# A change to a kernel

A Trainium2 kernel in raw Bass. Each change is traced through the code before it is run; then its result is given, and at the end why.

## The inputs

From the reference program:

~~~python
kernel_name = 'mk_conv_preact_d2_conv_nchw16_c7ac28'
_drawn_inputs = setup_inputs
def setup_inputs(seed: int = 0):
    np.random.seed(seed)
    _w = jnp.asarray
    def _rec_inputs():
        import jax
        import jax.numpy as jnp
        _gk = jax.random.key(seed)
        x = -0.000125 + 0.9999 * jax.random.normal(jax.random.fold_in(_gk, 1), (8, 16, 512, 512), jnp.float32)
        return x
    x = _rec_inputs()
    def _L0_conv_setup():
        import jax, jax.numpy as jnp
        import numpy as np
        from jax import lax
        K = 3
        P = 1
        _CONV_PAD = K - 1 - P
        def _rconv(a, w):
            return lax.conv_general_dilated(a, w, window_strides=(1, 1), padding=[(_CONV_PAD, _CONV_PAD), (_CONV_PAD, _CONV_PAD)], dimension_numbers=('NCHW', 'OIHW', 'NCHW'))
        key = jax.random.key(seed)
        k1, k2, k3, k4, k5 = jax.random.split(key, 5)
        N, C_IN, C_OUT, H, W = (8, 16, 16, 512, 512)
        x = jax.random.normal(k1, (N, C_IN, H, W), dtype=jnp.float32)
        scale = 1.0 / np.sqrt(C_IN * K * K)
        w_real = jax.random.normal(k2, (C_IN, C_OUT, K, K), dtype=jnp.float32) * scale
        w_imag = jax.random.normal(k3, (C_IN, C_OUT, K, K), dtype=jnp.float32) * scale
        b_real = jax.random.normal(k4, (C_OUT,), dtype=jnp.float32) * scale
        b_imag = jax.random.normal(k5, (C_OUT,), dtype=jnp.float32) * scale
        return {'x': x, 'w_real': w_real, 'w_imag': w_imag, 'b_real': b_real, 'b_imag': b_imag}
    _L0_conv_all = _L0_conv_setup()
    _L0_conv_in = {k: v for k, v in _L0_conv_all.items() if k in ('w_real', 'w_imag', 'b_real', 'b_imag', )}
    del _L0_conv_all
    def _L1_conv_setup():
        import jax, jax.numpy as jnp
        import numpy as np
        from jax import lax
        KERNEL_SIZE = 15
        def _mean_filter(x, k):
            B, C, H, W = x.shape
            pad = k // 2
            kh = jnp.ones((1, 1, k, 1), x.dtype) / k
            kw = jnp.ones((1, 1, 1, k), x.dtype) / k
            xr = x.reshape(B * C, 1, H, W)
            y = lax.conv_general_dilated(xr, kh, (1, 1), [(pad, pad), (0, 0)])
            y = lax.conv_general_dilated(y, kw, (1, 1), [(0, 0), (pad, pad)])
            return y.reshape(B, C, H, W)
        key = jax.random.key(seed)
        x = jax.random.normal(key, (8, 16, 512, 512), dtype=jnp.float32)
        return {'x': x}
    _L1_conv_all = _L1_conv_setup()
    _L1_conv_in = {k: v for k, v in _L1_conv_all.items() if k in ()}
    del _L1_conv_all
    return {
        "x": x,
        "L0_conv_w_real": _L0_conv_in["w_real"],
        "L0_conv_w_imag": _L0_conv_in["w_imag"],
        "L0_conv_b_real": _L0_conv_in["b_real"],
        "L0_conv_b_imag": _L0_conv_in["b_imag"],
    }
def setup_inputs(seed=0):
    import zlib
    import numpy as np
    out = dict(_drawn_inputs(seed))
    spreads = {}
    factors = {'L0_conv_b_real': 200.0, 'L0_conv_b_imag': 200.0}
    for name, (base, spread) in spreads.items():
        noise = np.random.default_rng([zlib.crc32(name.encode()), seed]).standard_normal(out[name].shape)
        drawn = base * np.exp(spread * noise) if base else spread * noise
        out[name] = jnp.asarray(drawn.astype(out[name].dtype))
    for name, factor in factors.items():
        out[name] = (out[name] * factor).astype(out[name].dtype)
    return out
~~~

## The kernel

This version passes the check below. Parts that the changes do not touch are left out, as marked.

~~~python
import itertools
from contextlib import ExitStack
import numpy as np
import concourse.bass as bass
from concourse import mybir
F32 = mybir.dt.float32
F16 = mybir.dt.float16
ALU = mybir.AluOpType
ACT = mybir.ActivationFunctionType
P = 128
B, C, H, W = 8, 16, 512, 512
HB = P // C
HL = HB // 2
HP = P // 2
T = H // HB
GROUP = 2 * HB
HALF = W // 2
NZ = 5
HZ = HALF + 8
K = 15
R = K // 2
EPS = 1e-5
CHUNK = 4
# ... lines 24 to 30 stand in the diff
BOX_SCALE = 16.0
PRIMED = 1
ROW_SCALE = 32.0
MAT_SCALE = 2048.0
TAB_SCALE = 65536.0
NS = 3
USES = [len(range(s, T // 2, NS)) for s in range(NS)]
NU = 3 * C
NV = P
# ... lines 40 to 42 left out
GROUP_T = 4
REC = 12 * HP + P
WRAP_SCALE = 4096.0
LOWER = [("base", 0), ("base", 1), ("cosine", 0), ("cosine", 1), ("cosine", 2),
         ("base", 2), ("wrap", 3), ("sine", 0), ("sine", 1), ("sine", 2)]
UPPER = [("base", 0), ("base", 1), ("sine", 0), ("sine", 1), ("sine", 2),
# ... lines 49 to 56 stand in the diff
    hb, c = p // HP * HL + p % HL, p % HP // HL
    h = (hb[:, None] * T + np.arange(T)[None, :])
    eye = np.eye(P)
    prev = np.zeros((P, P))
    nxt = np.zeros((P, P))
    for m in range(P):
        prev[(hb == hb[m] - 1) & (c == c[m]), m] = 1
        nxt[(hb == hb[m] + 1) & (c == c[m]), m] = 1
    def kern(n):
        n = np.asarray(n)
        odd = n % 2 == 1
        return np.where(odd, 2.0 / W / np.tan(np.pi * np.where(odd, n, 1) / W), 0.0)
# ... lines 69 to 99 left out
    trig = np.stack([np.cos(th * h), np.sin(th * h)], 1)
    virt = np.stack([np.ones_like(h) / H, np.cos(th * h) / H, np.sin(th * h) / H, 0.0 * h], 2)
    box = np.abs(np.arange(BAND)[None, :] - R - np.arange(P)[:, None]) <= R
    out = {
        "ident": eye, "prev": prev, "next_": nxt,
        "group_mean": (c[:, None] // 2 == c[None, :] // 2) / GROUP,
        "hilbert16": split(hil * TAB_SCALE)[..., 0:HALF], "hilbert32": hil,
        "cosw": np.broadcast_to(np.cos(th * wsep), (P, *wsep.shape)),
        "to_virtual": tov, "from_virtual": fromv,
        "ident16": eye, "band16": box,
        "stack_virtual": stackv.reshape(NV, P), "wrap_h16": wrap.reshape(T, P, P),
# ... lines 111 to 116 stand in the diff
        "trig_h": trig, "virt_h": virt,
        "hilbert_kernel": np.tile(kern(np.arange(W)), (P, 1)),
    }
    return {k: np.ascontiguousarray(v, dtype=np.float16 if k.endswith("16") else np.float32)
            for k, v in out.items()}
def build(nc, x, w_real, w_imag, b_real, b_imag, tab, bd_dram, out):
    x_v = x.rearrange("b c (s hl t) w -> b s c hl (t w)", s=2, hl=HL)
    out_v = out.rearrange("b c (s hl t) w -> b s c hl (t w)", s=2, hl=HL)
    with ExitStack() as ctx:
        def sb(name, shape, dt=F32):
            return ctx.enter_context(nc.sbuf_tensor(name, shape, dt))
        def sem(name):
            return ctx.enter_context(nc.semaphore(name))
        img = sb("img", [P, T, W])
        tb = {n: sb(n, list(tab[n].shape), tab[n].dtype) for n in TABLES if n not in IN_DRAM}
        vmat = sb("vmat", [NV, 12, NV], F16)
        cosw, sinw = tb["cosw"][:, :, QUARTER:], tb["cosw"][:, :, 0:HALF]
        arena = sb("arena", [P, 16 * W])
        piece = [arena[:, i * W:(i + 1) * W] for i in range(16)]
        gp_flat = [piece[1 + s].bitcast(F16) for s in range(NG)]
        gp = [piece[1 + s].bitcast(F16).rearrange("p (l j) -> p l j", l=2) for s in range(NG)]
# ... lines 138 to 147 stand in the diff
        q_row = [ob[2][:, s, :].rearrange("p (a j) -> p a j", a=2) for s in range(2)]
        stage = [ob_all[:, 0:3 * W].bitcast(F16), ob_all[:, 3 * W:6 * W].bitcast(F16),
                 arena[:, 12 * W:15 * W].bitcast(F16)]
        STAGED = 12 * HP
        GROUPS = T // GROUP_T
        BY_VECTOR = [g for g in range(GROUPS) if g % 4 == 3]
        STORES = [len(range(s, GROUPS, len(stage))) for s in range(len(stage))]
        assert GROUP_T * STAGED <= 6 * W
        vbase, vrow, vterm = q_row[0], q_row[1], term_row[0]
        hv = [sb(f"hv{l}", [NV, 2, HZ], F16) for l in range(2)]
        bd_all = sb("bd_all", [P, RB, REC], F16)
# ... lines 159 to 166 stand in the diff
        g32 = [piece[0], g32_more[:]]
        xT_more = sb("xT_more", [P, W])
        xT = [row.bitcast(F16).rearrange("p (k m) -> p k m", k=8) for row in (piece[9], xT_more[:])]
        wrap_row = sb("wrap_row", [P, W], F16)
        wrap_high = sb("wrap_high", [P, W], F16)
        block_mat = sb("block_mat", [P, 9, P])
        kappa = sb("kappa", [P, 3, T, 2])
        bias_c = sb("bias_c", [P, 2, T, 2])
        known = sb("known", [P, T, 2])
        half_row = sb("half_row", [P, NG, 2])
# ... lines 177 to 184 stand in the diff
        sc = sb("sc", [P, 28])
        h_odd = ctx.enter_context(nc.psum_tensor("h_odd", [P, W], F32))
        h_ps = ctx.enter_context(nc.psum_tensor("h_ps", [P, 2, W], F32))
        p0_own = [ctx.enter_context(nc.psum_tensor(f"p0_{i}", [P, W], F32)) for i in range(3)]
        p0 = [p0_own[0][:], h_ps[:, 1], p0_own[1][:], p0_own[2][:]]
        p1 = ctx.enter_context(nc.psum_tensor("p1", [P, W], F32))
        p2 = ctx.enter_context(nc.psum_tensor("p2", [P, W], F32))
        uv_ps, c_ps = p0[2], p0[3]
# ... lines 193 to 199 stand in the diff
        loaded = [sem(f"loaded{k}") for k in range(NCH - LAG // CHUNK)]
        loaded_pair = [sem(f"loaded_pair{q}") for q in range(LAG // 2)]
        uvw_ready, uv_summed, rows_counted = sem("uvw_ready"), sem("uv_summed"), sem("rows_counted")
        chain = sem("chain")
        s_mean, s_gmean, s_dev, s_gvar = sem("s_mean"), sem("s_gmean"), sem("s_dev"), sem("s_gvar")
        s_var, s_sd, s_scale, s_vsum, s_vscale = (sem("s_var"), sem("s_sd"), sem("s_scale"),
# ... lines 206 to 226 left out
        p1_ready, p2_ready, p0_ready = sem("p1_ready"), sem("p2_ready"), sem("p0_ready")
        t1_done, t2_done, first_added, q_done, x1_done = (sem("t1_done"), sem("t2_done"), sem("first_added"), sem("q_done"),
                                                      sem("x1_done"))
        x1_counted, half_made, x1_whole, stat_fixed = (sem("x1_counted"), sem("half_made"), sem("x1_whole"),
                                                       sem("stat_fixed"))
        bias_in, bias_added = sem("bias_in"), sem("bias_added")
        base_ready, pool_matrices = sem("base_ready"), sem("pool_matrices")
# ... lines 234 to 243 stand in the diff
        raw = [flat[:, i * 144:(i + 1) * 144].rearrange("p (o a b) -> p o a b", o=C, a=3) for i in range(2)]
        vraw = [flat[:, (2 + i) * 144:(3 + i) * 144].rearrange("p (o a b) -> p o a b", o=C, a=3)
                for i in range(2)]
        aa = flat[:, 576:864].rearrange("p (r f o b) -> p r f o b", r=2, f=3, o=C)
        base = flat[:, 864:1152].rearrange("p (f j o) -> p f j o", f=3, j=6)
        spaced = flat[:, 1152:1152 + 6 * NU].rearrange("p (j m) -> p j m", j=6)
        spaced16 = flat[:, 1440:1440 + 6 * NU].bitcast(F16).rearrange("p (j m) -> p j m", j=12)
        def room(ap, at):
            return ap[:, at:at + T * C].rearrange("p (t o) -> p t o", o=C)
        scratch, scratch_g = room(flat, 2048), room(flat, 4096)
        full = [room(flat, 2048 + T * C), room(ob_all, 0)]
# ... lines 255 to 258 left out
        def wait_rows(engine, b, t):
            if t >= T - LAG:
                engine.wait_ge(loaded_pair[(t - (T - LAG)) // 2], b * 32 + 32)
            elif t % CHUNK == 0:
                engine.wait_ge(loaded[t // CHUNK], b * 32 + 32)
# ... lines 264 to 278 left out
        def _(sp):
            sp.wait_ge(zeroed, 1)
            for i, wr in enumerate((w_real, w_imag)):
                w_flat = wr.rearrange("i o a b -> i (o a b)")
                for k in range(2):
                    sp.dma_start(flat[k * HP:(k + 1) * HP, i * 144:(i + 1) * 144],
                                 w_flat.unsqueeze(1).broadcast_to([C, HL, 144])).then_inc(w_in, 16)
                for k in range(3):
                    sp.dma_start(flat[32 * k:32 * k + C, (2 + i) * 144:(3 + i) * 144], w_flat).then_inc(w_in, 16)
            for i, br in enumerate((b_real, b_imag)):
                sp.dma_start(sc[0:HP:HL, 20 + i:21 + i], br.rearrange("(c o) -> c o", o=1)).then_inc(w_in, 16)
            for n in TABLES:
                if n not in IN_DRAM:
                    sp.dma_start(tb[n][:], tab[n]).then_inc(tab_in, 16)
            def load(b, k):
                for i in range(2):
                    sp.dma_start(img[i * HP:(i + 1) * HP, k * CHUNK:(k + 1) * CHUNK, :].rearrange("p t w -> p (t w)"),
                                 x_v[b, i, :, :, k * CHUNK * W:(k + 1) * CHUNK * W]).then_inc(loaded[k], 16)
            def load_pair(b, t):
                for i in range(2):
                    sp.dma_start(img[i * HP:(i + 1) * HP, t:t + 2, :].rearrange("p t w -> p (t w)"),
                                 x_v[b, i, :, :, t * W:(t + 2) * W]).then_inc(loaded_pair[(t - (T - LAG)) // 2], 16)
            def store(b, j, s):
                sp.wait_ge(row_out, PRIMED + b * T + j * 2 + 2)
                for i in range(2):
                    sp.dma_start(out_v[b, i, :, :, j * (2 * W):(j + 1) * (2 * W)],
                                 ob[s][i * HP:(i + 1) * HP].rearrange("p t w -> p (t w)")).then_inc(stored[s], 16)
# ... lines 306 to 309 left out
            sp.dma_start(bd_dram[:, :, STAGED:REC], tab["wrap_h16"]).then_inc(wrap_stored, 16)
            sp.wait_ge(matrices_made, 2)
            for t in range(T - LAG + CHUNK, T - CHUNK, 2):
                load_pair(0, t)
            sp.wait_ge(vmat_spaced, 1)
            for at in (0, HP):
                for k in range(3):
                    sp.dma_start(vmat[at + k * C:at + (k + 1) * C, :, at:at + NU],
                                 spaced16[32 * k:32 * k + C, :, :]).then_inc(vmat_in, 16)
            for g in range(GROUPS):
                if g == 2:
                    sp.wait_ge(vmat_in, 96)
                    sp.wait_ge(setup_done, 1)
                    for t in range(T - LAG, T - LAG + CHUNK, 2):
                        load_pair(0, t)
                if g in BY_VECTOR:
                    sp.wait_ge(bd_made, BY_VECTOR.index(g) + 1)
                else:
                    sp.wait_ge(bd_made_act, g + 1 - len([v for v in BY_VECTOR if v < g]))
# ... lines 329 to 331 left out
            for s in range(len(stage)):
                sp.wait_ge(bd_stored[s], 16 * STORES[s])
            sp.wait_ge(wrap_stored, 16)
            sp.dma_start(tail, tab["hilbert_kernel"]).then_inc(bias_in, 16)
            def matrices(b):
                def fetch(t, s):
                    sp.dma_start(bd_all[:, s], bd_dram[t]).then_inc(bd_in[s], 16)
                def turn(t, s, first):
                    sp.wait_ge(g_split, b * T + t + (PRIMED + 1))
                    sp.sem_inc(split_seen, 1)
                    if first * NG + s >= 2:
                        sp.wait_ge(h_made, b * T + t + (PRIMED - 1))
                        sp.sem_inc(slot_seen, 1)
                    for i in range(2):
                        sp.dma_start_transpose(xT[s % 2][:, :, (1 - i) * HP:(2 - i) * HP],
                                               gp_flat[s][i * HP:(i + 1) * HP]).then_inc(xt_in[s % 2], 16)
                sp.wait_ge(uv_summed, PRIMED + (b + 1) * NCH)
                for t in range(RB):
                    fetch(t, t)
                for t in range(NG):
                    turn(t, t, 0)
                    if t > RB:
                        sp.wait_ge(p0_ready, b * T + (PRIMED + t - RB))
                        fetch(t - 1, (t - 1) % RB)
                with sp.Fori(1, T // NG) as i:
                    for s in range(NG):
                        turn(i * NG + s, s, 1)
                        sp.wait_ge(p0_ready, b * T + i * NG + (PRIMED + s - RB))
# ... lines 360 to 378 stand in the diff
        def _(pe):
            mm = nc.tensor.matmul
            pe.wait_ge(tab_in, 16 * len(tb))
            def group_mean(n):
                pe.wait_ge(s_mean, n)
                mm(c_ps[:, 16:17], tb["group_mean"][:], sc[:, 0:1], start=True, stop=True).then_inc(s_gmean, 1)
            def group_variance(n):
                pe.wait_ge(s_dev, n)
                mm(c_ps[:, 17:18], tb["group_mean"][:], sc[:, 3:4], start=True, stop=True).then_inc(s_gvar, 1)
            def virtual_scales(b):
                pe.wait_ge(s_scale, b * 2 + 1)
                mm(c_ps[0:NV, 18:20], tb["to_virtual"][:], sc[:, 8:10], start=True, stop=True).then_inc(s_vsum, 1)
# ... lines 391 to 419 left out
            def edge_terms(mat, rows):
                def add(c0, c1, j, z, first, last):
# ... lines 422 to 433 left out
            def sum_part(b, q, part):
                k, r = q * 2 // CHUNK, q * 2 % CHUNK
                if part == 0:
                    wait_rows(pe, b, 2 * q)
                    if r == 0:
                        pe.wait_ge(uvw_ready, b * NCH + k + 1)
                cols = slice(part * HALF, (part + 1) * HALF)
# ... lines 441 to 451 left out
            def front_hilbert(b, i, s, first):
                n = b * T + i * NG + s
                pe.wait_ge(xt_in[s % 2], 32 * (b * (T // 2) + i * (NG // 2) + s // 2 + 1))
                if first * NG + s >= 1:
                    pe.wait_ge(h_split, PRIMED + n - 1)
                hilbert(lambda a: hrow_ps[s % 2][:, a * HALF:(a + 1) * HALF], xT[s % 2], HALF).then_inc(h_made, 1)
            def layer0(b):
# ... lines 459 to 474 left out
                mm(p0[2], tb["stack_virtual"][:], vrow[0:NV, :, :], start=True, stop=True).then_inc(v_stacked, 1)
# ... lines 476 to 478 left out
                def operands(s):
                    def half_terms(bank, j, i3, half, opens, closes):
                        lm, lp = ((0, 0), (0, 1), (1, 0))[i3]
                        rows = slice(half * HP, (half + 1) * HP)
# ... lines 483 to 497 left out
                def late_base(s, steps):
                    half_terms, wrap_terms = operands(s)
                    for i3 in steps:
                        if i3 < 3:
                            half_terms(p0[s % RB], 0, i3, 1, False, False)
                        else:
                            wrap_terms(1, True).then_inc(p0_ready, 1)
                def mix(i, s, first):
# ... lines 506 to 538 left out
                    pe.wait_ge(h_split, PRIMED + n + 1)
                    if first * NG + s >= RB:
                        pe.wait_ge(x1_done, PRIMED + n - (RB - 1))
# ... lines 542 to 544 left out
                    for r in range(10):
                        if r == min(LOWER.index(("cosine", 0)), UPPER.index(("sine", 0))):
                            pe.wait_ge(t1_done, PRIMED + n)
                            pe.wait_ge(t2_done, PRIMED + n)
# ... lines 549 to 575 left out
                for s in range(NG):
                    front(T // NG - 1, s, T // NG - 1)
                    mix(T // NG - 1, s, T // NG - 1)
                pe.wait_ge(p0_half, (b + 1) * T)
                pe.sem_inc(mix_step, 1)
                late_base(NG - 1, range(4))
# ... lines 582 to 628 stand in the diff
                if follow:
                    sum_part(b + 1, (T - LAG) // 2 - 1, 1)
                    for k in range((T - LAG) // CHUNK, NCH):
                        sum_rows(b + 1, k)
                    input_statistics(b + 1)
            for k in range(NCH):
                if k == NCH - SCRATCH // CHUNK:
# ... lines 636 to 645 left out
        def _(act):
            def copy(out_, in_):
                return nc.scalar.activation(out_, in_, ACT.Identity)
# ... lines 649 to 651 left out
            act.wait_ge(tab_in, 16 * len(tb))
            for k, (engine, j) in enumerate(CASTS):
                nth = len([e for e, _ in CASTS[:k] if e == engine])
                act.wait_ge(sums_made if engine == "vector" else sums_made_pool, nth + 1)
                copy(smat[:, :, j], (full if engine == "vector" else full_g)[nth % 2]).then_inc(casted, 1)
            act.wait_ge(casted, len(CASTS))
            act.wait_ge(matrices_made, 2)
            for g in range(GROUPS):
# ... lines 660 to 664 left out
                rows = smat[:, g * GROUP_T:(g + 1) * GROUP_T].rearrange("p t j o -> p (t j o)")
# ... lines 666 to 669 left out
            def virtual_input(b):
                act.wait_ge(uv_summed, PRIMED + (b + 1) * NCH)
                nc.scalar.activation(halves(uv32), parity(uv_ps[:]), ACT.Identity).then_inc(uv_kept, 1)
                act.wait_ge(vxt_made, b + 1)
                copy(uvT, uvT_ps).then_inc(vxt_kept, 1)
            act.wait_ge(bd_made, len(BY_VECTOR))
            act.wait_ge(bd_made_act, GROUPS - len(BY_VECTOR))
            def image(b, follow):
                virtual_input(b)
                deviation(b * 2 + 1)
                act.wait_ge(s_scale, b * 2 + 1)
                act.wait_ge(row_out, PRIMED + b * T)
                def normalise(i, s, first=1):
                    n = b * T + i * NG + s
                    if first > 0:
                        act.wait_ge(p0_ready, PRIMED + n - (NG - 1))
                    row = parity(img[:, i * NG + s, :])
                    if first * NG + s > 0:
                        act.wait_ge(g_split, PRIMED + n - 1)
                    nc.scalar.activation(halves(gp[s][:, 0, :]), row, ACT.Identity, bias=sc[:, 9:10], scale=sc[:, 8:9])
                    nc.scalar.activation(halves(g32[s % 2]), row, ACT.Identity,
                                         bias=sc[:, 9:10], scale=sc[:, 8:9]).then_inc(g_done, 1)
                def keep_hilbert(n, s, first=1):
                    act.wait_ge(h_made, PRIMED + n + 1)
                    if first * NG + s >= RB:
                        act.wait_ge(p0_ready, PRIMED + n - (RB - 1))
# ... lines 696 to 705 left out
                def add_half_row(n, t, s):
                    act.wait_ge(half_made, n + 1)
                    act.sem_inc(half_seen, 1)
                    for a in range(2):
                        row = img[:, t, a:W:2]
                        ins = nc.scalar.activation(row, row, ACT.Identity, bias=half_row[:, s, a:a + 1])
                    ins.then_inc(x1_whole, 1)
                def virtual_base():
                    act.wait_ge(v_mixed, b + 1)
                    act.wait_ge(edge_kept, b + 1)
                    for a in range(2):
                        ins = nc.scalar.activation(vbase[0:NV, a, :], p0[0][0:NV, a * HALF:(a + 1) * HALF], ACT.Identity,
                                                   bias=edge[0:NV, 6 + a:7 + a], scale=unscale[0:NV])
# ... lines 719 to 734 left out
                nc.scalar.activation(wrap_high[:], p0[2], ACT.Identity, scale=sc[:, 27:28]).then_inc(v_high, 1)
# ... lines 736 to 755 left out
                    if t + 1 < T:
                        half_mean(b * T + t + 1, t + 1, (t + 1) % NG, T // NG - 1)
                deviation(b * 2 + 2)
                act.wait_ge(s_scale, b * 2 + 2)
                def scaled(out_, in_, scale, bias=None):
# ... lines 761 to 792 stand in the diff
                            load_next(k * CHUNK, CHUNK, loaded[k])
                        if u >= T - R and u % 2 == 1:
                            load_next(u - R - 2, 2, loaded_pair[(u - (T - R)) // 2])
                            if u >= T - R + 2:
                                load_next(u - 3, 2, loaded_pair[(u - (T - R)) // 2 + 3])
                if follow:
                    load_next(T - 2, 2, loaded_pair[LAG // 2 - 1])
                    act.wait_ge(banded, (b + 1) * T)
            with act.Fori(0, B - 1) as b:
                image(b, True)
            image(B - 1, False)
        @block.vector
        def _(dve):
# ... lines 806 to 811 left out
            dve.sem_inc(uv_summed, PRIMED)
# ... lines 813 to 818 left out
            dve.wait_ge(tab_in, 16 * len(tb))
# ... lines 820 to 863 left out
            for blk, krow, col, swap, sr, si in ((0, 0, 1, False, 1, 1), (0, 0, 2, True, 1, -1),
                                                 (1, 2, 0, False, 1, 1), (2, 2, 0, True, -1, 1)):
                rows = slice(32 * blk, 32 * blk + C)
# ... lines 867 to 869 left out
            V.tensor_tensor(spaced16[:, 6:12], spaced, spaced16[:, 0:6], ALU.subtract).then_inc(vmat_spaced, 1)
            def spread_rows(g):
                if g >= len(stage):
                    dve.wait_ge(bd_stored[g % 3], 16 * (g // 3))
                rows = slice(g * GROUP_T, (g + 1) * GROUP_T)
# ... lines 875 to 887 left out
            for primed in (t1_done, t2_done, first_added, q_done, x1_done, g_split, h_made, h_split, p0_ready,
                           row_out, *stored):
                dve.sem_inc(primed, PRIMED)
            def count_row(b, t):
                if t % 2 == 0:
                    wait_rows(dve, b, t)
                V.bn_stats(stat[:, t, :], img[:, t, :]).then_inc(rows_counted, 1)
# ... lines 895 to 900 left out
            def statistics(n, b, of_input):
# ... lines 902 to 911 left out
                V.scalar_tensor_tensor(sc[:, 3:4], sc[:, 2:3], sc[:, 2:3], sc[:, 1:2],
                                       ALU.mult, ALU.add).then_inc(s_dev, 1)
                dve.wait_ge(s_gvar, n)
                V.tensor_scalar(sc[:, 4:5], c_ps[:, 17:18], EPS, None, ALU.add).then_inc(s_var, 1)
# ... lines 916 to 934 left out
            def scales(b, i):
# ... lines 936 to 966 left out
                V.tensor_tensor(hv[1][:, :, HALF:HALF + 4:3], vedge[:], hv[0][:, :, HALF:HALF + 4:3],
                                ALU.subtract).then_inc(vz_split, 1)
            def layer0(b):
# ... lines 970 to 975 left out
                V.tensor_tensor(img[:, 0, 0:1], img[:, 0, 0:1], bcol[:, 0:1], ALU.add).then_inc(bias_added, 1)
                dve.wait_ge(bias_added, 2 * b + 1)
                dve.wait_ge(bias_in, 16 * b + 16)
                V.scalar_tensor_tensor(img[:, 0, :], tail[:], bcol[:, 1:2], img[:, 0, :],
                                       ALU.mult, ALU.add).then_inc(bias_added, 1)
# ... lines 981 to 992 left out
                V.tensor_tensor(vrow[0:NV], vbase[0:NV], t1[0:NV], ALU.add).then_inc(v_rows, 1)
                def low_hilbert(n, s):
                    dve.wait_ge(h_kept, n + 1)
                    V.scalar_tensor_tensor(hp[s % RB][:, 1], halves(hrow_ps[s % 2]), 1.0 / TAB_SCALE, hp[s % RB][:, 0],
                                           ALU.mult, ALU.subtract).then_inc(h_split, 1)
# ... lines 998 to 1001 left out
                V.scalar_tensor_tensor(known[:, 0, 0:1], bcol[:, 0:1], 1.0 / HALF, known[:, 0, 0:1],
                                       ALU.mult, ALU.add).then_inc(c_kept, 1)
                dve.wait_ge(v_high, b + 1)
                V.scalar_tensor_tensor(wrap_row[:], p0[2], sc[:, 26:27], wrap_high[:],
                                       ALU.mult, ALU.subtract).then_inc(v_wrap, 1)
# ... lines 1007 to 1024 left out
                def wave_terms(n, t, s, first):
                    t1, t2 = term_row[s % 2]
                    if first * NG + s > 1:
                        dve.wait_ge(q_done, PRIMED + n - 1)
# ... lines 1029 to 1040 left out
                def finish_row(n, t, s, first):
                    dve.wait_ge(q_done, PRIMED + n + 1)
                    dve.wait_ge(p0_ready, PRIMED + n + 1)
                    V.scalar_tensor_tensor(parity(img[:, t, :]), halves(p0[s % RB]), unscale, q_row[s % 2],
                                           ALU.mult, ALU.add).then_inc(x1_done, 1)
                    dve.wait_ge(x1_done, PRIMED + n + 1)
                    V.bn_stats(stat[:, t, :], img[:, t, :]).then_inc(x1_counted, 1)
# ... lines 1048 to 1056 left out
                def sum_head(t):
                    dve.wait_ge(x1_whole, b * T + t + 1)
                    if t == 1:
                        ins = V.tensor_tensor(head, img[:, 0, :], img[:, 1, :], ALU.add)
                    else:
                        dve.wait_ge(head_chain, b * (R - 1) + t - 1)
                        ins = V.tensor_tensor(head, head, img[:, t, :], ALU.add)
                    ins.then_inc(head_chain if t < R else presummed, 1)
# ... lines 1065 to 1081 left out
                    finish_row(b * T + t, t, t % NG, T // NG)
                dve.wait_ge(half_made, (b + 1) * T)
                V.scalar_tensor_tensor(parity_mean, parity_mean, 0.5, known[:], ALU.mult, ALU.add).then_inc(stat_fixed, 1)
                dve.wait_ge(stat_fixed, b + 1)
                statistics(b * 2 + 2, b, False)
            def layer1(b, follow):
# ... lines 1088 to 1101 stand in the diff
                        dve.wait_ge(stored[j % NS], PRIMED + 32 * (b * USES[j % NS] + j // NS))
                    dve.wait_ge(banded, b * T + u + 1)
                    V.scalar_tensor_tensor(ob[j % NS][:, u % 2, :], p0[0], 1.0 / (K * K * BOX_SCALE), img[:, u, :],
                                           ALU.mult, ALU.add).then_inc(row_out, 1)
# ... lines 1106 to 1121 stand in the diff
                            counted[0] = t + 1
                add_box(T - 1)
                if follow:
                    for t in range(counted[0], T):
                        count_row(b + 1, t)
            scales(0, 0)
            assert links[0] == FIRST_LINKS, links[0]
            with dve.Fori(0, B - 1) as b:
# ... lines 1130 to 1136 left out
        def _(pool):
            G = nc.gpsimd
            pool.wait_ge(max_w, 1)
            G.partition_all_reduce(sc[:, 1:2], sc[:, 0:1], P, bass.bass_isa.ReduceOp.max).then_inc(max_all, 1)
            pool.wait_ge(tab_in, 16 * len(tb))
            def sum_weights(b, k):
                pool.wait_ge(uv_summed, PRIMED + b * NCH + max(k - 1, 0))
                rows = tb["virt_h"][:, k * CHUNK:(k + 1) * CHUNK, :].rearrange("p t j -> p (t j)")
# ... lines 1145 to 1156 left out
            for n, j in enumerate(range(4, 6)):
                row_sum(G, link, scratch_g, full_g[n % 2], j).then_inc(sums_made_pool, 1)
# ... lines 1159 to 1163 left out
            def layer0(b):
                def split_g(n, s):
                    pool.wait_ge(g_done, n + 1)
                    G.tensor_tensor(gp[s][:, 1, :], g32[s % 2], gp[s][:, 0, :], ALU.subtract).then_inc(g_split, 1)
                def add_terms(n, t, s, first):
                    q = q_row[s % 2]
                    if first * NG + s > 1:
                        pool.wait_ge(x1_done, PRIMED + n - 1)
                    pool.wait_ge(t1_done, PRIMED + n + 1)
                    G.tensor_tensor(q, term_row[s % 2][0], parity(img[:, t, :]), ALU.add).then_inc(first_added, 1)
                    pool.wait_ge(first_added, PRIMED + n + 1)
                    pool.wait_ge(t2_done, PRIMED + n + 1)
                    G.tensor_tensor(q, q, term_row[s % 2][1], ALU.add).then_inc(q_done, 1)
                def presum(n, t):
                    at_r, rows = t - (T - R), R - 1
                    pool.wait_ge(x1_whole, n + 1)
# ... lines 1180 to 1183 left out
                    else:
                        pool.wait_ge(tail_chain, b * (rows - 1) + at_r - 1)
                        ins = G.tensor_tensor(tail, tail, img[:, t, :], ALU.add)
                    ins.then_inc(tail_chain if at_r < rows else presummed, 1)
# ... lines 1188 to 1204 left out
                        slot(i, s, 1)
                for t in range(T - NG, T):
                    slot(t // NG, t % NG, t // NG, sum_t=t - 5 if t - 5 >= T - R else None)
                add_terms(b * T + T - 1, T - 1, (T - 1) % NG, T // NG)
                for t in range(T - 5, T):
# ... lines 1210 to 1226 stand in the diff
            pool.wait_ge(setup_done, 1)
            with pool.Fori(0, B - 1) as b:
                layer0(b)
                layer1(b, True)
            layer0(B - 1)
            layer1(B - 1, False)
_INS = ["x", "L0_conv_w_real", "L0_conv_w_imag", "L0_conv_b_real", "L0_conv_b_imag"]
def kernel(**inputs):
# ... lines 1235 to 1242 left out
    tab = {}
    for name, a in tables().items():
        arrays[f"tab_{name}"] = a
        tab[name] = nc.dram_tensor(f"tab_{name}", a.shape, mybir.dt.from_np(a.dtype), kind="ExternalInput").ap()
# ... lines 1247 to 1251 left out
~~~

## The check

Each version is built for the chip and then run in the instruction-level simulator with its race detector on. The run must end, and the outputs must be finite and agree with the reference within bounds. A version can fail by a data race, a semaphore race, a deadlock, NaN or inf, wrong values, a read of memory that it has not written, or a refusal by the build. The simulator fills memory that was never written with NaN and refuses most reads of bytes that still belong to an earlier tile. The race detector takes semaphore waits and drains, with what follows from them, as order. Queue order serves between TensorE's matmuls and transposes, except in the row-tile case below; on another engine it does not order a compute instruction's write after an earlier compute instruction's read, whatever the distance. It also counts as data races, when nothing orders them, two engines on one PSUM bank and 32-partition quadrant, reads included; two matmuls from different row tiles of one tiling mode into one bank and quadrant; and two Pool instructions in which different Q7 cores both read or both write the same 16 partitions, the cores being counted from each operand's start partition. A wait on an engine's compute instruction covers its earlier compute instructions. Most reads of SBUF or PSUM bytes last written under another tensor's name are refused, padding included.

## Change 1, to the kernel above

~~~diff
--- before.py
+++ after.py
@@ -24,7 +24,9 @@
 NCH = T // CHUNK
 CASTS = [("vector", 0), ("gpsimd", 4), ("vector", 1), ("gpsimd", 5), ("vector", 2), ("vector", 3)]
 SCRATCH = 16
-NDIFF = T - K
+NDIFF = T - 1
+NTURN = 4
+COPIES = 5
 LAG = 16
 NQ = W // P
 BAND = P + 2 * R
@@ -49,8 +51,8 @@
          ("base", 2), ("cosine", 0), ("cosine", 1), ("cosine", 2), ("wrap", 3)]
 TABLES = ["ident", "prev", "next_", "group_mean", "cosw",
           "to_virtual", "from_virtual", "stack_virtual", "low_rows", "c_mask", "trig_h", "trig_swapped", "virt_h",
-          "hilbert_kernel", "hl_mask", "hilbert32", "wrap_h16", "ident16", "hl_mask16", "hb_mask16", "band16", "hilbert16"]
-IN_DRAM = ("hilbert_kernel", "wrap_h16")
+          "hilbert_kernel", "hl_mask", "ends", "no_row", "hilbert32", "wrap_h16", "ident16", "hl_mask16", "hb_mask16", "band16", "hilbert16"]
+IN_DRAM = ("hilbert_kernel", "wrap_h16", "no_row")
 def tables():
     th = 2 * np.pi / W
     p = np.arange(P)
@@ -111,6 +113,7 @@
         "low_rows": np.repeat([low for _, low, _ in kinds], C)[:, None],
         "trig_swapped": np.roll(trig, HP, 0),
         "hl_mask16": (p % HL)[:, None] == np.arange(HL)[None, :],
+        "ends": np.stack([hb == 0, -1.0 * (hb == HB - 1)], 1), "no_row": np.zeros((C, R * W)),
         "hl_mask": (p % HL)[:, None] == np.arange(HL)[None, :],
         "hb_mask16": hb[:, None] == hb[None, :],
         "c_mask": c[:, None] == np.arange(C)[None, :],
@@ -138,10 +141,13 @@
         uv32, uvT = piece[7], piece[8].rearrange("p (k m) -> p k m", k=4)
         hp = [piece[10 + s].bitcast(F16).rearrange("p (l a n) -> p l a n", l=2, a=2) for s in range(RB)]
         smat = arena[:, 0:12 * W].bitcast(F16).rearrange("p (t j o) -> p t j o", t=T, j=12)
-        diff = [piece[s] for s in range(2)]
-        parts = [piece[2 + s].bitcast(F16).rearrange("p (l k m) -> p l k m", l=2, k=NQ) for s in range(2)]
+        diff = [piece[s] for s in (0, 1, 11)]
+        parts = [piece[s].bitcast(F16).rearrange("p (l k m) -> p l k m", l=2, k=NQ) for s in (2, 3, 12)]
         head, tail = piece[14], piece[15]
-        kept_row = [piece[4 + r] for r in range(R - 1)] + [head]
+        across = [piece[4 + r] for r in range(R)]
+        across_all = arena[:, 4 * W:(4 + R) * W]
+        def diff_row(u):
+            return across[u - 1] if u <= R else diff[u % 3] if u < T - R else across[u - (T - R)]
         ob_all = sb("ob_all", [P, NS * 2 * W])
         ob = [ob_all[:, s * 2 * W:(s + 1) * 2 * W].rearrange("p (r w) -> p r w", r=2) for s in range(NS)]
         term_row = [[ob[s][:, i, :].rearrange("p (a j) -> p a j", a=2) for i in range(2)] for s in range(2)]
@@ -159,8 +165,6 @@
         bd = [bd_all[:, s, 0:STAGED].rearrange("p (j m) -> p j m", j=12) for s in range(RB)]
         wrap_mat = [bd_all[:, s, STAGED:REC] for s in range(RB)]
         flat_bd = bd_all[:].rearrange("p s r -> p (s r)").bitcast(F32)
-        turn_mat = {n: flat_bd[:, i * P:(i + 1) * P]
-                    for i, n in enumerate(("ident", "neg_ident", "neg_prev", "next_"))}
         uvw = [flat_bd[:, W + i * 16 * C:W + (i + 1) * 16 * C].rearrange("p (j c) -> p j c", j=16)
                for i in range(2)]
         g32_more = sb("g32_more", [P, W])
@@ -177,8 +181,7 @@
         vmean = sb("vmean", [NV, 2])
         vedge = sb("vedge", [NV, 2, 2])
         vwrap = sb("vwrap", [P, 3, 2])
-        mean_in = sb("mean_in", [P, C])
-        mean_row = sb("mean_row", [P, C])
+        edge_bias = sb("edge_bias", [P, 2])
         edge = sb("edge", [P, 8])
         stat = sb("stat", [P, T, 6])
         parity_mean = stat[:, :, 1:6:3]
@@ -193,7 +196,8 @@
         hrow_ps = [h_ps[:, 0], h_odd[:]]
         uvT_ps = h_odd[:].rearrange("p (k m) -> p k m", k=4)
         c_tab = h_ps[:, 1, 0:3 * P].rearrange("p (i t a) -> p i t a", i=3, a=2)
-        turned_ps = [h_ps[:, s, :].rearrange("p (k m) -> p k m", k=NQ) for s in range(2)]
+        turned_ps = [bank.rearrange("p (k m) -> p k m", k=NQ)
+                     for bank in (h_ps[:, 0, :], h_ps[:, 1, :], h_odd[:], p1[:])]
         tab_in, w_in, zeroed = sem("tab_in"), sem("w_in"), sem("zeroed")
         setup_chain, setup_done = sem("setup_chain"), sem("setup_done")
         vmat_spaced, vmat_in = sem("vmat_spaced"), sem("vmat_in")
@@ -234,10 +238,9 @@
         max_w, max_all = sem("max_w"), sem("max_all")
         moved, presummed, head_ready, tail_ready = sem("moved"), sem("presummed"), sem("head_ready"), sem("tail_ready")
         head_chain, tail_chain = sem("head_chain"), sem("tail_chain")
-        mats_ready, mean_made, mean_spread = sem("mats_ready"), sem("mean_made"), sem("mean_spread")
-        mean_kept, bordered = sem("mean_kept"), sem("bordered")
+        ends_ready, scaled_row = sem("ends_ready"), sem("scaled_row")
+        before_in, after_in = sem("before_in"), sem("after_in")
         turned, high_done, low_done, banded = sem("turned"), sem("high_done"), sem("low_done"), sem("banded")
-        row_kept = sem("row_kept")
         row_out, stores_held, half_seen = sem("row_out"), sem("stores_held"), sem("half_seen")
         stored = [sem(f"stored{s}") for s in range(NS)]
         flat = img[:, T - SCRATCH:T, :].rearrange("p t w -> p (t w)")
@@ -360,19 +363,45 @@
                         fetch(i * NG + s - 1, (s - 1) % RB)
                 sp.wait_ge(p0_ready, (b + 1) * T + (PRIMED - RB))
                 fetch(T - 1, (T - 1) % RB)
+            def rows_before(b):
+                def shifted(first, rows):
+                    to, at = across_all[:, first * W:(first + rows) * W], T - R + first
+                    of = img[:, at:at + rows, :].rearrange("p t w -> p (t w)")
+                    for hl in range(HL - 1):
+                        sp.dma_start(to[hl + 1:P:HL], of[hl:P:HL]).then_inc(before_in, 16)
+                    sp.dma_start(to[HP:P:HL], of[HL - 1:HP:HL]).then_inc(before_in, 16)
+                sp.wait_ge(p0_ready, (b + 1) * T + PRIMED)
+                sp.dma_start(across_all[0:HP:HL], tab["no_row"]).then_inc(before_in, 16)
+                sp.wait_ge(x1_whole, (b + 1) * T - 3)
+                shifted(0, 4)
+                sp.wait_ge(x1_whole, (b + 1) * T)
+                shifted(4, 3)
+            def rows_after(b):
+                of = img[:, 0:R, :].rearrange("p t w -> p (t w)")
+                sp.wait_ge(turned, b * T + R + 1)
+                for hl in range(HL - 1):
+                    sp.dma_start(across_all[hl:P:HL], of[hl + 1:P:HL]).then_inc(after_in, 16)
+                sp.dma_start(across_all[HL - 1:HP:HL], of[HP:P:HL]).then_inc(after_in, 16)
+                sp.dma_start(across_all[HP + HL - 1:P:HL], tab["no_row"]).then_inc(after_in, 16)
             with sp.Fori(0, B - 1) as b:
                 matrices(b)
+                rows_before(b)
                 for j in range(T // 2):
                     if j == T // 2 - 2:
                         sp.wait_ge(loaded_pair[LAG // 2 - 1], b * 32 + 64)
                         sp.sem_inc(stores_held, 1)
                     store(b, j, j % NS)
+                    if j == 2:
+                        rows_after(b)
                     if j == 4:
                         sp.wait_ge(turned, b * T + 1)
                         sp.dma_start(tail, tab["hilbert_kernel"]).then_inc(bias_in, 16)
             matrices(B - 1)
+            rows_before(B - 1)
             for j in range(T // 2):
                 store(B - 1, j, j % NS)
+                if j == 2:
+                    rows_after(B - 1)
             for s in range(NS):
                 sp.wait_ge(stored[s], PRIMED + 32 * B * USES[s])
         @block.tensor
@@ -582,47 +611,38 @@
                 group_mean(b * 2 + 2)
                 group_variance(b * 2 + 2)
             def layer1(b, follow):
-                def turn_row(u, *terms):
+                def turn_first():
                     for k in range(NQ):
-                        for i, (mat, row) in enumerate(terms):
-                            m = mm(turned_ps[u % 2][:, k, :], row[:, k * P:(k + 1) * P], mat,
-                                   start=(i == 0), stop=(i == len(terms) - 1))
+                        cols = slice(k * P, (k + 1) * P)
+                        mm(turned_ps[0][:, k, :], head[:, cols], tb["ident"][:], start=True, stop=False)
+                        m = mm(turned_ps[0][:, k, :], tail[:, cols], tb["prev"][:], start=False, stop=True)
                     m.then_inc(turned, 1)
                 def turn_step(u):
-                    if u >= 2:
-                        pe.wait_ge(low_done, b * T + u - 1)
-                    if u <= R:
-                        turn_row(u, (turn_mat["ident"], img[:, u + R, :]),
-                                 (turn_mat["neg_prev"], img[:, u + T - R - 1, :]))
-                    elif u < T - R:
-                        pe.wait_ge(moved, b * NDIFF + u - R)
-                        turn_row(u, (turn_mat["ident"], diff[u % 2]))
-                    else:
-                        pe.wait_ge(row_kept, b * R + u - (T - R) + 1)
-                        turn_row(u, (turn_mat["next_"], kept_row[u - (T - R)]),
-                                 (turn_mat["neg_ident"], img[:, u - R - 1, :]))
+                    if u >= NTURN:
+                        pe.wait_ge(low_done, b * T + u - (NTURN - 1))
+                    pe.wait_ge(scaled_row, b * NDIFF + u)
+                    for k in range(NQ):
+                        m = nc.tensor.transpose(turned_ps[u % NTURN][:, k, :], diff_row(u)[:, k * P:(k + 1) * P],
+                                                tb["ident"][:])
+                    m.then_inc(turned, 1)
                 def box_row(u):
                     pe.wait_ge(low_done, b * T + u + 1)
                     pe.wait_ge(row_out, PRIMED + b * T + u)
                     for k in range(NQ):
                         lo, hi = max(k * P - R, 0), min(k * P + P + R, W)
                         for l in range(2):
-                            m = mm(p0[0][:, lo:hi], parts[u % 2][:, l, k, :],
+                            m = mm(p0[0][:, lo:hi], parts[u % 3][:, l, k, :],
                                    tb["band16"][:, lo - k * P + R:hi - k * P + R],
                                    start=(u == 0 and k == 0 and l == 0),
                                    stop=(u == T - 1 and k == NQ - 1 and l == 1), skip_group_check=True)
                     m.then_inc(banded, 1)
                 pe.wait_ge(head_ready, b + 1)
                 pe.wait_ge(tail_ready, b + 1)
-                turn_row(0, (tb["ident"][:], head[:]), (tb["prev"][:], tail[:]))
-                pe.wait_ge(mean_made, b + 1)
-                mm(c_ps[:, 24:24 + C], sc[:, 24:25].broadcast_to([P, P]), mean_in[:], start=True, stop=True).then_inc(mean_spread, 1)
-                pe.wait_ge(mats_ready, b * 4 + 2)
+                turn_first()
+                turn_step(1)
                 for u in range(T):
-                    if u + 1 < T:
-                        if u + 1 == T - R:
-                            pe.wait_ge(mats_ready, b * 4 + 4)
-                        turn_step(u + 1)
+                    if u + 2 < T:
+                        turn_step(u + 2)
                     box_row(u)
                     if follow and u > LAG:
                         sum_part(b + 1, (u - LAG - 1) // 2, (u - LAG - 1) % 2)
@@ -761,32 +781,34 @@
                     if bias is None:
                         return nc.scalar.activation(out_, in_, ACT.Identity, scale=scale)
                     return nc.scalar.activation(out_, in_, ACT.Identity, bias=bias, scale=scale)
+                def scale_row(u):
+                    act.wait_ge(moved, b * NDIFF + u)
+                    bias = edge_bias[:, 0:1] if u <= R else edge_bias[:, 1:2] if u >= T - R else None
+                    scaled(diff_row(u), diff_row(u), sc[:, 10:11], bias).then_inc(scaled_row, 1)
                 def high_part(u):
-                    if R < u < T - R or u == 0:
-                        act.wait_ge(turned, b * T + u + 1)
-                    else:
-                        act.wait_ge(bordered, b * (2 * R) + (u if u <= R else u - (T - R) + R + 1))
-                    if u >= 2:
-                        act.wait_ge(banded, b * T + u - 1)
-                    copy(parts[u % 2][:, 0], turned_ps[u % 2]).then_inc(high_done, 1)
+                    act.wait_ge(turned, b * T + u + 1)
+                    if u >= 3:
+                        act.wait_ge(banded, b * T + u - 2)
+                    copy(parts[u % 3][:, 0], turned_ps[u % NTURN]).then_inc(high_done, 1)
                 act.wait_ge(presummed, b * 2 + 2)
                 scaled(head, head, sc[:, 10:11], sc[:, 18:19]).then_inc(head_ready, 1)
-                scaled(turn_mat["ident"], tb["ident"][:], sc[:, 10:11]).then_inc(mats_ready, 1)
-                scaled(turn_mat["neg_prev"], tb["prev"][:], sc[:, 17:18]).then_inc(mats_ready, 1)
+                act.wait_ge(ends_ready, b + 1)
+                scale_row(1)
+                scale_row(2)
                 high_part(0)
-                scaled(turn_mat["next_"], tb["next_"][:], sc[:, 10:11]).then_inc(mats_ready, 1)
-                scaled(turn_mat["neg_ident"], tb["ident"][:], sc[:, 17:18]).then_inc(mats_ready, 1)
                 def load_next(t, rows, signal):
                     act.wait_ge(row_out, PRIMED + b * T + t + rows)
-                    if t + rows <= NDIFF:
-                        act.wait_ge(moved, b * NDIFF + t + rows)
+                    if t + rows + R <= NDIFF:
+                        act.wait_ge(moved, b * NDIFF + t + rows + R)
+                    if t < R:
+                        act.wait_ge(after_in, (b + 1) * (16 * COPIES))
                     for i in range(2):
                         act.dma_start(img[i * HP:(i + 1) * HP, t:t + rows, :].rearrange("p t w -> p (t w)"),
                                       x_v[b + 1, i, :, :, t * W:(t + rows) * W]).then_inc(signal, 16)
                 for u in range(1, T):
+                    if u + 2 < T:
+                        scale_row(u + 2)
                     high_part(u)
-                    if u <= R:
-                        copy(kept_row[u - 1], img[:, u - 1, :]).then_inc(row_kept, 1)
                     if follow:
                         k = u // CHUNK - 2
                         if u % CHUNK == CHUNK - 1 and 0 <= k < NCH - LAG // CHUNK:
@@ -1088,14 +1110,8 @@
                 counted = [0]
                 def low_part(u):
                     dve.wait_ge(high_done, b * T + u + 1)
-                    V.tensor_tensor(parts[u % 2][:, 1], turned_ps[u % 2], parts[u % 2][:, 0],
+                    V.tensor_tensor(parts[u % 3][:, 1], turned_ps[u % NTURN], parts[u % 3][:, 0],
                                     ALU.subtract).then_inc(low_done, 1)
-                def border(u):
-                    dve.wait_ge(turned, b * T + u + 1)
-                    first, op = (0, ALU.add) if u <= R else (HP + HL - 1, ALU.subtract)
-                    edge_cols = turned_ps[u % 2][:, :, first:first + HP - HL + 1:HL]
-                    V.tensor_tensor(edge_cols, edge_cols, mean_row[:].unsqueeze(1).broadcast_to([P, NQ, C]),
-                                    op).then_inc(bordered, 1)
                 def add_box(u):
                     j = u // 2
                     if u % 2 == 0:
@@ -1106,16 +1122,13 @@
                 dve.wait_ge(presummed, b * 2 + 2)
                 dve.wait_ge(s_scale, b * 2 + 2)
                 V.tensor_scalar(tail, tail, sc[:, 10:11], sc[:, 23:24], ALU.mult, ALU.add).then_inc(tail_ready, 1)
-                V.tensor_scalar(mean_in[:], tb["c_mask"][:], sc[:, 14:15], None, ALU.mult).then_inc(mean_made, 1)
-                dve.wait_ge(mean_spread, b + 1)
-                V.tensor_copy(mean_row[:], c_ps[:, 24:24 + C]).then_inc(mean_kept, 1)
-                dve.wait_ge(mean_kept, b + 1)
-                for u in range(T):
-                    low_part(u)
-                    if u >= 1:
-                        add_box(u - 1)
-                    if u + 1 <= R or T - R <= u + 1 < T:
-                        border(u + 1)
+                V.tensor_scalar(edge_bias[:], tb["ends"][:], sc[:, 14:15], None, ALU.mult).then_inc(ends_ready, 1)
+                low_part(0)
+                low_part(1)
+                for u in range(1, T):
+                    add_box(u - 1)
+                    if u + 1 < T:
+                        low_part(u + 1)
                     if follow and u >= LAG:
                         for t in range(counted[0], u - LAG + 1 + min(max(u - (T - R - 1), 0), 4)):
                             count_row(b + 1, t)
@@ -1210,17 +1223,24 @@
                     presum(b * T + t, t)
             def layer1(b, follow):
                 def difference(u):
-                    if u >= R + 3:
-                        pool.wait_ge(turned, b * T + u - 1)
-                    G.tensor_tensor(diff[u % 2], img[:, u + R, :], img[:, u - R - 1, :],
-                                    ALU.subtract).then_inc(moved, 1)
+                    if u <= R:
+                        pool.wait_ge(before_in, b * 144 + (80 if u <= 4 else 144))
+                        more, less = img[:, u + R, :], diff_row(u)
+                    elif u < T - R:
+                        if u > R + 3:
+                            pool.wait_ge(turned, b * T + u - 2)
+                        more, less = img[:, u + R, :], img[:, u - R - 1, :]
+                    else:
+                        pool.wait_ge(after_in, (b + 1) * (16 * COPIES))
+                        more, less = diff_row(u), img[:, u - R - 1, :]
+                    G.tensor_tensor(diff_row(u), more, less, ALU.subtract).then_inc(moved, 1)
                 pool.wait_ge(s_scale, b * 2 + 2)
-                for u in range(R + 1, T - R):
+                for u in range(1, T):
                     difference(u)
                     if follow and u >= LAG - 1 and (u - (LAG - 1)) % CHUNK == 0:
                         sum_weights(b + 1, (u - (LAG - 1)) // CHUNK)
                 if follow:
-                    for k in range((T - R - LAG) // CHUNK + 1, NCH):
+                    for k in range((T - LAG) // CHUNK + 1, NCH):
                         sum_weights(b + 1, k)
             for k in range(NCH):
                 sum_weights(0, k)
~~~

### Trace

1. Hunks in diff order.
 - `NDIFF = T - 1`, `NTURN = 4`, `COPIES = 5`: moved counts per image, turned PSUM slots, DMA copies.
 - Tables `ends` [P,2] and `no_row` [C, R*W]; the latter stays in DRAM.
 - `diff` = pieces 0, 1, 11; `parts` = 2, 3, 12; `across` = 4 to 10; `diff_row(u)`; `kept_row` goes.
 - `turn_mat`, `mean_in` and `mean_row` go; `edge_bias` [P,2] comes.
 - `turned_ps` over h_ps[0], h_ps[1], h_odd and p1.
 - Semaphores: `ends_ready`, `scaled_row`, `before_in`, `after_in` come; mats, mean, bordered and row_kept go.
 - SP: `rows_before`, `rows_after`.
 - PE: `turn_first`, `turn_step` as a transpose, two ahead; `parts[u % 3]`.
 - ACT: `scale_row`, `high_part`, new waits in `load_next`.
 - DVE: `edge_bias`, `low_part` one ahead, no `border`.
 - Pool: `difference` for u = 1..63, a changed `sum_weights` tail.

2. Sizes. HB = 8, HL = 4, HP = 64, T = 64, R = 7, NCH = 16. SBUF growth is `ends` and `edge_bias`, 16 bytes per partition, less two [P,16] tensors, 128 bytes. The space shrinks. `p1` and the other banks already exist, one 2 KiB bank each.

3. Does the shift move the right rows? Partition is s*64 + c*4 + hl. `to[1:128:4]` takes `of[0:128:4]`, 32 partitions each, and likewise hl 2 and 3. `to[64:128:4]` takes `of[3:64:4]`, 16 each. `no_row` fills 0:64:4, 16 partitions by 3584 elements, matching [16, 7*512]. For u = 1 the missing row is -7, the previous block's row 57 = T - R, index 0, which is `across[0]`. For u = 57 the row wanted is 64, the next block's row 0, again `across[0]`. Indices hold, and all 128 partitions are written in both directions.

4. Edge values. In block 0, u <= R, `less` is 0, so scale * row plus `ends[:,0]` * sc14 gives the full normalised row. In block 7, u >= 57, `more` is 0 and the bias is -sc14, giving minus the normalised row. Elsewhere the constant cancels in the difference. Values agree, taking sc14 as the mean term that the old border used.

5. Slot reuse. `diff[u % 3]`: u = 8 to 10 need no earlier diff reader in this image. u = 11 waits `turned` 9 of the image, which covers turn 8. `scale_row(u)` waits moved u, since Pool increments once per u from 1, and the transpose waits scaled_row u. `parts[u % 3]`: u = 3 waits banded 1, which is row 0. `turned_ps[u % 4]`: turn 4 waits low_done 1, row 0; low 0 itself waited high_done 1. Turn 63 waits low_done 60, row 59. These close.

6. Does the new lookahead deadlock? PE before box 0 needs turn 2, thus scaled 2, issued by ACT before high 0. Before box 1 it needs scaled 3, which ACT issues before high 1. At u = 3 ACT's high waits banded 1, already issued by PE after turn 2. DVE does low 0 and low 1, then add_box 0, which waits banded 1. box 0 needs only low 0. PE's box 1 waits row_out of add 0. No cycle.

7. `rows_after` follows store j = 2, i.e. row_out of 6 rows, and waits turned 8, the transpose of u = 7. It overwrites `across` after the last early reader. It sends 3 + 1 + 1 = 5 copies, 80 counts. Pool waits `(b + 1) * 80` from u = 57, and `load_next` for t < 7 also waits 80 per image, so images rows 0..6 are not overwritten early. This wait covers every increment so far; it closes.

8. `before_in` is a different matter. Count per image: `no_row` 16, `shifted(0, 4)` 3 + 1 = 4 copies, 64, so 80; `shifted(4, 3)` another 64, so 144. Pool: `pool.wait_ge(before_in, b * 144 + (80 if u <= 4 else 144))`. Question: can the 80 be met by increments other than the first five copies?

9. Between the groups SP has only `sp.wait_ge(x1_whole, (b + 1) * T)`. That waits on ACT's finished rows, not on the first group's arrival. Nothing on SP waits for `before_in`. Pool consumes the 80 only after `s_scale` b*2+2, and does not hold SP back. So for image 0 all nine copies, 144 counts, can be in flight before 80 has been reached by the first five.

10. Does queue order save it? All come from SP. The Trainium skill's DMA page states that completion is not FIFO per issuing engine, and that when two DMAs in flight share one semaphore a wait for the earlier one can be filled by the later one's counts. Copies of 16 and of 32 partitions both take part here. So 80 may be reached with, say, four of the first group plus one of `shifted(4, 3)`, and Pool at u = 1 reads `across[0]` while its copy is still landing. The wait is one that different increments can meet.

11. Is another order hidden? `s_scale` follows the layer statistics, which depend on img rows, not on these copies. A wait on DVE or ACT for `before_in` would have to be in an omitted line; the semaphore is new and the diff shows only Pool waiting on it. Other shared DMA semaphores in the printed code, `loaded[k]`, `xt_in[s % 2]`, `stored[s]`, have either a full-count wait or a consumer wait between successive groups; this one has neither.

12. Remaining places. The four h_ps/h_odd/p1 banks are first written after `head_ready`/`tail_ready`, hence after layer 0's readers; the return to layer 0 rests partly on omitted lines. The fp32 transpose into fp32 PSUM is legal. `edge_bias` is read by ACT after `ends_ready`. Pool's `sum_weights` tail: inside u = 15, 19, ..., 63 gives k = 0..12, and the tail range (48 // 4 + 1 = 13)..15 completes 16.

13. Weighing: arithmetic, slots and progress hold. The one fault is the partial threshold 80 on `before_in` with nine unordered copies. It exists in image 0 on every schedule as an unordered increment against a wait. The stale read of `across` is its consequence. The forecast is a semaphore race reported on `before_in`.

Verdict before the run: it fails with a semaphore race (chance of passing: 12 in 100).

### Result

The version failed with a semaphore race.

~~~text
SemaphoreRace: Pool (I-13800) waits for semaphore $215 before_in >= 80, which can be met by SP (I-432) (incremented it to 16), SP (I-434) (incremented it to 32), SP (I-435) (incremented it to 48), SP (I-436) (incremented it to 64), SP (I-437) (incremented it to 80) and also by SP (I-437) (incremented it to 80), SP (I-439) (incremented it to 96), SP (I-440) (incremented it to 112), SP (I-441) (incremented it to 128), SP (I-442) (incremented it to 144): on hardware the wait may pass after either.
~~~

## Trying a fix

Steps 8 to 10 found it: Pool's `before_in >= 80` may count I-432 to I-437, or later copies I-439 to I-442. SP must see 80 before issuing `shifted(4, 3)`; one SP wait keeps both thresholds and the early first group. `after_in` has only full-count waits.

~~~diff
--- before.py
+++ after.py
@@ -376,4 +376,5 @@
                 shifted(0, 4)
                 sp.wait_ge(x1_whole, (b + 1) * T)
+                sp.wait_ge(before_in, b * 144 + 80)
                 shifted(4, 3)
             def rows_after(b):
~~~

The last four copies now follow all five increments that make up 80, so Pool's early wait has one meaning. Image b adds 144 in all, and the next image's copies follow Pool's full wait through `p0_ready`. SP waits only for its own issued copies, so no cycle arises, and no semaphore or space is added. A second fault in PSUM or arena reuse, resting on left-out lines, remains the main risk. Chance of passing: 82 in 100.

The patched version passed the check.

The run confirms the cure, with no second fault showing in the simulator; the patched version was not run on a chip. The SP wait gives up overlap between the two groups of copies. "SP must see 80" is too strong: Pool could wait for 144 throughout, or the groups could use separate semaphores. "or later copies I-439 to I-442" omits I-437: those four alone give 64.

## Why change 1 failed

The Trainium skill's DMA page gives the rule: DMAs in flight together on one semaphore need not complete in issue order, so a partial count names no copy. An uncounted increment is safe once ordered after the wait or after the counted increments. Before the change PE read border rows through `neg_prev` and `next_`, with no such copies. On a chip Pool could subtract with `across` rows still landing; not run there.

The trace in hindsight. The forecast was right. Step 10 decided it, on the counts of step 8 and the missing wait of step 9. Its example takes four copies of the first group and one of the second, the message one and four; both give five increments. Step 11 left room for a wait on `before_in` in an omitted line, but those lines stand unchanged from the version before, which has no such semaphore, so the diff alone settles it. Its "this one has neither" holds only for the wait for 80, since Pool's wait for 144 is a full count. Step 12 rested partly on left-out lines for the return of the four PSUM banks to layer 0. The patched version, which keeps the transpose, `scale_row` and the slot scheme, settles for the simulator the doubt of step 12 and bears out steps 5, 6 and 7 in their conclusions. The trace named no second fault, and the run of the patched version showed none.

To carry over. When a change puts two groups of DMAs on one semaphore and a consumer waits for the first group's partial count, check that no copy of the second group can start until the first group has fully landed or that wait has passed; otherwise wait for the full count or give each group its own semaphore. A wait on the source data of the second group does not give that order.
